# A change to a kernel

A Trainium2 kernel in raw Bass. Each change is traced through the code before it is run; then its result is given, and at the end why.

## The inputs

From the reference program:

~~~python
kernel_name = 'mk_sandwich_d1_jaxref_r8_8b87e7'
~~~

The reference program's inputs, by name, type and shape:

~~~text
L0_attn_hidden_states: float32 [2, 512, 512]
L0_attn_Wq_a: float32 [512, 192]
L0_attn_q_a_ln_w: float32 [192]
L0_attn_Wq_b: float32 [192, 6144]
L0_attn_Wkv_a: float32 [512, 128]
L0_attn_kv_a_ln_w: float32 [64]
L0_attn_Wkv_b: float32 [64, 8192]
L0_attn_Wo: float32 [4096, 512]
L0_ffn_w1q: float32 [1376, 128]
L0_ffn_a1: float32 [2, 512]
L0_ffn_b1: float32 [1376, 2]
L0_ffn_w3q: float32 [1376, 128]
L0_ffn_a3: float32 [2, 512]
L0_ffn_b3: float32 [1376, 2]
L0_ffn_w2q: float32 [512, 344]
L0_ffn_a2: float32 [2, 1376]
L0_ffn_b2: float32 [512, 2]
~~~

## The kernel

This version passes the check below. Parts that the changes do not touch are left out, as marked.

~~~python
import concourse.bass as bass
from concourse import mybir
import numpy as np
F32 = mybir.dt.float32
F32R = mybir.dt.float32r
ALU = mybir.AluOpType
ACT = mybir.ActivationFunctionType
AX = mybir.AxisListType
P = 128
BATCH, SEQ, D = 2, 512, 512
TOK = BATCH * SEQ
TB = TOK // P
QB = SEQ // P
DC = D // P
H, PAIRS = 32, 16
RQ, RKV = 192, 64
NOPE, ROPE, VD = 128, 64, 128
HR = ROPE // 2
LAT = RQ + RKV + ROPE
SCALE = float(NOPE + ROPE) ** -0.5
LN_EPS, RMS_EPS = 1e-5, 1e-6
BIG = 3.0e38
XB = 5
YB = (0, 1, 4)
TQ = (4, XB)
UNITS = 2 * QB
PU = BATCH * UNITS
HID, RANK = 1376, 2
FOLD = 4
W2C = HID // FOLD
RT = (W2C + P - 1) // P
RROWS = [min(P, W2C - P * r) for r in range(RT)]
SQ_COLS = 2 * 2 * P + 2 * RKV + 2 * 2 * ROPE
SV_COLS = 2 * RKV + 2 * D
LORA_SCALE = 0.5
CST_BYTES = 4 * (3 * SEQ + 8)
class Semaphores(dict):
    __getattr__ = dict.__getitem__
class Map:
    def __init__(self, nc, start, end):
        self.nc, self.at, self.end = nc, start, end
    def take(self, name, shape, dt=F32):
        t = self.nc.alloc_sbuf_tensor_at(name, shape, dt, offset=self.at)
        self.at += (4 * int(np.prod(shape[1:])) + 31) // 32 * 32
        assert self.at <= self.end, (name, self.at, self.end)
        return t
def build(nc, x_d, wa_d, lnw_d, cst_d, kcs_d, sq_d, sv_d, w13_d, bs_d, a13_d, a2_d, w2_d, b2_d, out_d):
    wvo_d = nc.dram_tensor("wvo_scratch", [PAIRS, P, D], F32, kind="Internal").ap()
# ... lines 49 to 54 left out
    ot = keep.take("ot", [P, TB, PAIRS, P])
    late = keep.at
    mask = cst[:, 0:SEQ]
    cos1 = cst[:, SEQ:2 * SEQ]
    sin1 = cst[:, 2 * SEQ:3 * SEQ]
    eps = keep_eps
    eps_ln, eps_rms = eps[:, 0:1], eps[:, 1:2]
    att = Map(nc, late, top)
    ql_hi = att.take("ql_hi", [P, 2, TOK], F32R)
    ql_lo = att.take("ql_lo", [P, 2, TOK], F32R)
    sq = att.take("sq", [P, SQ_COLS])
    w1_hi = att.take("w1_hi", [P, 2, P], F32R)
    w1_lo = att.take("w1_lo", [P, 2, P], F32R)
    w2 = att.take("w2", [P, 2, P], F32R)
    kt_hi = att.take("kt_hi", [P, TOK], F32R)
    kt_lo = att.take("kt_lo", [P, TOK], F32R)
    kvn = att.take("kvn", [P, TB, P])
    sv = att.take("sv", [P, SV_COLS])
    qt_hi = att.take("qt_hi", [P, BATCH, 2, SEQ], F32R)
    qt_lo = att.take("qt_lo", [P, BATCH, 2, SEQ], F32R)
    small = att.take("small", [P, 64])
    qrot = att.take("qrot", [P, 2, SEQ])
    qswp = att.take("qswp", [P, 2, SEQ])
    ss = att.take("ss", [P, 2, SEQ])
    pr = att.take("pr", [P, 4, SEQ])
    rb = att.take("rb", [P, QB, 2, RKV])
    rsb = att.take("rsb", [P, SEQ])
    vs = att.take("vs", [P, D])
    pt = att.take("pt", [P, 2, 2, QB, SEQ])
    negmax = small[:, 0:8]
    rsum = small[:, 8:24]
    rinv = small[:, 24:32]
    fir = Map(nc, start + 4 * P + 32 + CST_BYTES, late)
    xa = fir.take("xa", [P, TB, D])
    xn = fir.take("xn", [P, TB, D])
    xt_hi = fir.take("xt_hi", [P, 4, DC, P], F32R)
    xt_lo = fir.take("xt_lo", [P, 4, DC, P], F32R)
    qn = fir.take("qn", [P, TB, 2 * P])
    fi2 = Map(nc, att.at, top)
    wa = fi2.take("wa", [P, DC, LAT])
    wa_hi = fi2.take("wa_hi", [P, DC, LAT], F32R)
# ... lines 96 to 102 left out
    pro = Map(nc, late, top - 4 * 2 * PAIRS * D)
    wv_raw = pro.take("wv_raw", [P, 3, 2, D])
    o_s = pro.take("o_s", [P, 2, 2, PAIRS // 2, P], F32R)
    x1 = pro.take("x1", [P, TB, D])
# ... lines 107 to 114 left out
    st2 = pro.take("st2", [P, 16])
    wv = Map(nc, top - 4 * 2 * PAIRS * D, top).take("wv", [P, PAIRS, 2, D], F32R)
    bs = nc.alloc_sbuf_tensor_at("bs", [96, HID], F32, offset=start + 4 * P + 32)
    ffn = Map(nc, start + 4 * P + 32 + CST_BYTES, late)
# ... lines 119 to 131 left out
    fs_hi = ff2.take("fs_hi", [P, 2, RT, SEQ], F32R)
    fs_lo = ff2.take("fs_lo", [P, 2, RT, SEQ], F32R)
    ff3 = Map(nc, late, late + 28 * 1024)
    wd = ff3.take("wd", [P, RT, D])
    wd_hi = ff3.take("wd_hi", [P, RT, D], F32R)
    wd_lo = ff3.take("wd_lo", [P, RT, D], F32R)
    z2 = ff3.take("z2", [P, 2, D])
    yo = ff3.take("yo", [P, 2, D])
    st3 = ff3.take("st3", [P, 2, 16])
    bank = [nc.alloc_psum_tensor(f"bank{i}", [P, 512], F32) for i in range(8)]
    def turned(u):
        return 2 if u < TB - 1 else 0
    def product(t):
        return t % 2 if t else 6
    def sems(phase, words):
        return Semaphores((n, nc.alloc_semaphore(f"{phase}_{n}")) for n in words.split())
    f = sems("first", """eps_set table_set stats_made_raw ident_zero ident_made wa_in lnw_in cst_in kcs_in stats_made std_made rstd_made xn_made
        x_turned xt_hi_made xt_split wa_hi_made wa_split lat_made squares_summed std_rms_made rstd_rms_made
        qn_made krot_parts kvn_made qk_turned qk_hi_made qk_split""")
    x_in = [nc.alloc_semaphore(f"x_in{t}") for t in range(TB)]
    a = sems("attention", """sq_in sv_in wq_made wq_hi_made wq_split q_made q_rotated pe_added qt_hi_made qt_split
        s_made s_masked exp_made p_turned p_moved o_made rinv_made rb_made r_made r_moved o_scaled
        wvo_made wvo_moved wvo_out""")
    c = sems("projection", """rstd2_made xn2_made wv_in0 wv_in1 wv_in2 wv_hi_made wv_split o_hi_made o_split o_used x1_in w13_in bs_in a13_in
        dve_step act_step std1_made z_made std2_made fold_made y_turned xt2_moved xf_moved lp_made lp_hi_made lp_split""")
    g = sems("forward", """wd_in b2_in a2_in w_hi_made w_split xf_hi_made xf_split bs_hi_made bs_split bs_fixed wd_hi_made wd_split
        gate_made up_made silu_made gu_made la_made fold_added fs_hi_made fs_split l2_hi_made l2_split
        b2_hi_made b2_lo_made b2_split y_made moments_raw moments_made std_made rstd_made shift_made z_made out_made
        out_sent0 out_sent1""")
    xb = x_d.rearrange("b (t p) d -> (b t) p d", p=P)
    ob = out_d.rearrange("b (t p) d -> (b t) p d", p=P)
    block = nc.Block()
    with block:
        @block.sync
        def _(sp):
            sp.dma_start(xa[:, 0, :], xb[0]).then_inc(x_in[0], 16)
# ... lines 168 to 174 left out
                sp.dma_start(xa[:, t, :], xb[t]).then_inc(x_in[t], 16)
            sp.dma_start(cst[:, :], cst_d).then_inc(f.cst_in, 16)
            sp.dma_start(sv[:, :], sv_d[0]).then_inc(a.sv_in, 16)
            with nc.sync.Fori(0, PAIRS - 1) as p:
                sp.wait_ge(a.wq_split, p + 1)
                sp.dma_start(sq[:, :], sq_d[bass.ds(p + 1, 1)].rearrange("a p n -> p (a n)")).then_inc(a.sq_in, 16)
                sp.wait_ge(a.wvo_made, p + 1)
                sp.dma_start(sv[:, :], sv_d[bass.ds(p + 1, 1)].rearrange("a p n -> p (a n)")).then_inc(a.sv_in, 16)
                sp.wait_ge(a.wvo_moved, p + 1)
                sp.dma_start(wvo_d[bass.ds(p, 1)].rearrange("a p n -> p (a n)"), vs[:, :]).then_inc(a.wvo_out, 16)
            sp.wait_ge(a.q_made, 4 * PAIRS)
            for k in range(PAIRS // 2):
                if k == 3:
                    sp.wait_ge(a.wvo_moved, PAIRS)
                    sp.dma_start(wvo_d[PAIRS - 1], vs[:, :]).then_inc(a.wvo_out, 16)
                if k >= 3:
                    sp.wait_ge(c.wv_split, k - 2)
                if k == PAIRS // 2 - 1:
                    sp.wait_ge(a.wvo_out, 16 * PAIRS)
                sp.dma_start(wv_raw[:, k % 3, :, :], wvo_d[2 * k:2 * k + 2].rearrange("a p n -> p a n"))\
                  .then_inc((c.wv_in0, c.wv_in1, c.wv_in2)[k % 3], 16)
            sp.wait_ge(a.o_scaled, 2 * PAIRS)
            sp.dma_start(x1[:, :, :], xb.rearrange("t p d -> p t d")).then_inc(c.x1_in, 16)
            sp.dma_start(w13[:, :, :], w13_d).then_inc(c.w13_in, 16)
            sp.dma_start(a13[:, :, :], a13_d).then_inc(c.a13_in, 16)
            sp.dma_start(bs[:, :], bs_d).then_inc(c.bs_in, 16)
            sp.wait_ge(c.o_used, 2 * TB)
            sp.dma_start(a2[:, :, :, :], a2_d).then_inc(g.a2_in, 16)
            sp.dma_start(wd[:, :, :], w2_d).then_inc(g.wd_in, 16)
# ... lines 204 to 210 left out
        def _(pool):
# ... lines 212 to 215 left out
            for k in range(DC):
                pool.wait_ge(f.wa_hi_made, k + 1)
                nc.gpsimd.tensor_tensor(wa_lo[:, k, :], wa[:, k, :], wa_hi[:, k, :].bitcast(F32), ALU.subtract)\
                  .then_inc(f.wa_split, 1)
            def add_rotated(gi, h, spread_before=None):
                if spread_before is not None:
                    pool.wait_ge(a.rb_made, spread_before)
                pool.wait_ge(a.q_rotated, gi + 1)
                nc.gpsimd.tensor_tensor(qrot[RKV:P, h, :], qrot[RKV:P, h, :], qswp[RKV:P, h, :], ALU.add)\
                  .then_inc(a.pe_added, 1)
            def spread(m, added, first=False):
                pool.wait_ge(a.pe_added, added)
                pool.wait_ge(a.rinv_made, m + 1)
                if not first:
                    pool.wait_ge(a.r_made, m)
                pool.wait_ge(f.kcs_in, 16)
                nc.gpsimd.tensor_copy(rb[:, :, :, :],
                                      rinv.rearrange("p (h i) -> p i h", h=2).unsqueeze(3).to_broadcast([P, QB, 2, RKV]))\
                  .then_inc(a.rb_made, 1)
            def body(p, first=False, last=False):
                for h in range(2):
                    add_rotated(4 * p + 2 + h, h, 2 * p if h == 0 and not first else None)
                spread(2 * p, 4 * p + 4, first)
                if not last:
                    for h in range(2):
                        add_rotated(4 * p + 4 + h, h, 2 * p + 1 if h == 0 else None)
                spread(2 * p + 1, 4 * p + (4 if last else 6))
# ... lines 243 to 248 left out
            for hf in range(2):
                for r in range(RT):
                    n = RROWS[r]
                    for k in range(1, FOLD):
# ... lines 253 to 256 left out
                        nc.gpsimd.tensor_tensor(fs[0:n, hf, r, :], gu[0:n, at(0), :] if k == 1 else fs[0:n, hf, r, :],
                                                gu[0:n, at(k), :], ALU.add).then_inc(g.fold_added, 1)
        @block.scalar
        def _(act):
            def lat_view(t):
                return bank[2 + t % 2]
            def weights_hi(w, first=False):
                act.wait_ge(a.wq_made, w + 1)
                if not first:
                    act.wait_ge(a.q_made, 4 * w)
                pv = bank[XB][:, 0:4 * RKV].rearrange("p (k h n) -> p k h n", k=2, h=2)
                rv = sq[:, SQ_COLS - 4 * ROPE:SQ_COLS].rearrange("p (k h n) -> p k h n", k=2, h=2)
                nc.scalar.activation(w1_hi[:, :, 0:RKV], pv[:, 0], ACT.Copy)
                nc.scalar.activation(w1_hi[:, :, RKV:P], rv[:, 0], ACT.Copy)
                nc.scalar.activation(w2[:, :, 0:RKV], pv[:, 1], ACT.Copy)
                nc.scalar.activation(w2[:, :, RKV:P], rv[:, 1], ACT.Copy).then_inc(a.wq_hi_made, 1)
            def query_hi(gi, b, h, s_done=None):
                act.wait_ge(a.pe_added, gi + 1)
                if s_done is not None:
                    act.wait_ge(a.s_made, s_done)
                nc.scalar.activation(qt_hi[:, b, h, :], qrot[:, h, :], ACT.Copy).then_inc(a.qt_hi_made, 1)
            def exponent(U, k, s_first=False, old=None):
                n = P * (k % QB + 1)
                act.wait_ge(a.s_masked, U + 1)
                if not s_first:
                    act.wait_ge(a.p_turned, U - 3)
                if old is not None:
                    act.wait_ge(a.rinv_made, old)
                nc.scalar.activation(pr[:, k % 4, 0:n], ss[:, k % 2, 0:n], ACT.Exp, bias=negmax[:, k % 8:k % 8 + 1],
                                     scale=-1.0, accum_out=rsum[:, k:k + 1]).then_inc(a.exp_made, 1)
            def move_p(U, k, old=None):
                i, h, b = k % QB, k // QB % 2, k // UNITS
                act.wait_ge(a.p_turned, U + 1)
                if old is not None:
                    act.wait_ge(a.o_made, old)
                nc.scalar.activation(pt[:, b, h, 0:i + 1, i * P:(i + 1) * P],
                                     bank[2 + k % 2][:, 0:(i + 1) * P].rearrange("p (j q) -> p j q", q=P),
                                     ACT.Copy).then_inc(a.p_moved, 1)
            def move_r(m, first=False):
                act.wait_ge(a.r_made, m + 1)
                if not first:
                    act.wait_ge(a.o_scaled, m)
                nc.scalar.activation(rsb[:, :], bank[XB][:, :], ACT.Copy).then_inc(a.r_moved, 1)
            def split_weights(k):
                act.wait_ge((c.wv_in0, c.wv_in1, c.wv_in2)[k % 3], 16 * (k // 3 + 1))
                for q in (2 * k, 2 * k + 1):
                    last = nc.scalar.activation(wv[:, PAIRS - 1 - q, 0, :], wv_raw[:, k % 3, q % 2, :], ACT.Copy)
                last.then_inc(c.wv_hi_made, 1)
            def split_output(t, hh):
                if t:
                    act.wait_ge(c.o_used, 2 * t + hh - 1)
                if hh:
                    act.wait_ge(a.o_scaled, 2 * PAIRS - (1 if t < QB else 0))
                nc.scalar.activation(o_s[:, hh, 0, :, :], ot[:, t, 8 * hh:8 * hh + 8, :], ACT.Copy)\
                  .then_inc(c.o_hi_made, 1)
            def lora_hi(u):
                act.wait_ge(c.lp_made, u + 1)
                nc.scalar.activation(lg[0:96, u * P:(u + 1) * P], bank[4][0:96, 0:P], ACT.Copy,
                                     scale=cst[0:96, 3 * SEQ:3 * SEQ + 1])
                nc.scalar.activation(lu[0:96, u * P:(u + 1) * P], bank[4][0:96, 0:P], ACT.Copy,
                                     scale=cst[0:96, 3 * SEQ + 1:3 * SEQ + 2]).then_inc(c.lp_hi_made, 1)
            def move_turned(u):
                act.wait_ge(c.y_turned, u + 1)
                if u:
                    act.wait_ge(c.lp_made, u)
                nc.scalar.activation(xn2t[:, :, :], bank[turned(u)][:, :].rearrange("p (c n) -> p c n", c=DC), ACT.Copy)
                nc.scalar.activation(xft[:, u * P:(u + 1) * P], bank[3][:, 0:P], ACT.Copy).then_inc(c.xt2_moved, 1)
            def body(p, first=False, last=False):
                for k in range(PU):
                    if last and k == 7:
                        split_output(0, 0)
                    move_p(PU * p + k, k, 2 * p - 1 + k // UNITS if k % UNITS == 0 and not first else None)
                    n = k + 2
                    if n < PU:
                        exponent(PU * p + n, n, first and n < 4, 2 * p if n == UNITS and not first else None)
                    elif not last:
                        exponent(PU * p + n, n - PU, False, 2 * p + 1 if n == PU else None)
                    if k == 1 and not last:
                        weights_hi(p + 1)
                    if k in (2, 4):
                        h = (k - 2) // 2
                        query_hi(4 * p + 2 + h, 1, h, None if first else PU * (p - 1) + UNITS + QB * (h + 1))
                    if k in (10, 12) and not last:
                        h = (k - 10) // 2
                        query_hi(4 * p + 4 + h, 0, h, PU * p + QB * (h + 1))
                    if k == 5 and not first:
                        move_r(2 * p - 1)
                    if k == 12:
                        move_r(2 * p, first)
                    if k == 9:
                        act.wait_ge(a.wvo_made, p + 1)
                        if not first:
                            act.wait_ge(a.wvo_out, 16 * p)
                        nc.scalar.activation(vs[:, :], bank[XB][:, :], ACT.Copy).then_inc(a.wvo_moved, 1)
            act.wait_ge(f.eps_set, 1)
            nc.scalar.activation(eps[:, 2:3], eps_ln, ACT.Sqrt).then_inc(f.table_set, 1)
            def deviation(t):
                act.wait_ge(f.stats_made, t + 1)
                nc.scalar.activation(st1[:, t, 8:9], st1[:, t, 7:8], ACT.Sqrt, bias=eps_ln).then_inc(f.std_made, 1)
            deviation(0)
            for t in range(TB + 4):
                if 0 <= t - 1 < TB:
# ... lines 359 to 362 left out
                    nc.scalar.activation(xt_hi[:, u % 4, :, :], bank[u % 2][:, :].rearrange("p (c n) -> p c n", c=DC),
                                         ACT.Copy).then_inc(f.xt_hi_made, 1)
                if 0 <= t - 3 < TB:
                    u = t - 3
# ... lines 367 to 374 left out
                if 0 <= t - 4 < TB:
# ... lines 376 to 378 left out
                    nc.scalar.activation(ql_hi[:, :, u * P:(u + 1) * P],
                                         tq[:, 0:2 * P].rearrange("p (c n) -> p c n", c=2), ACT.Copy)
                    nc.scalar.activation(kt_hi[:, u * P:(u + 1) * P], tq[:, 2 * P:3 * P], ACT.Copy)\
                      .then_inc(f.qk_hi_made, 1)
                if t == 0:
                    act.wait_ge(f.wa_in, 16)
                    for k in range(DC):
                        nc.scalar.activation(wa_hi[:, k, :], wa[:, k, :], ACT.Copy).then_inc(f.wa_hi_made, 1)
                if t + 1 < TB:
                    deviation(t + 1)
                if t == 4:
                    weights_hi(0, first=True)
                if t in (TB + 2, TB + 3):
                    query_hi(t - TB - 2, 0, t - TB - 2)
            exponent(0, 0, True)
            exponent(1, 1, True)
            body(0, first=True)
            with nc.scalar.Fori(1, PAIRS - 1) as p:
                body(p)
            body(PAIRS - 1, last=True)
            split_output(0, 1)
            act.wait_ge(a.o_made, 2 * PAIRS)
            split_weights(3)
            move_r(2 * PAIRS - 1)
            for k in range(4, PAIRS // 2):
                if k == PAIRS // 2 - 1:
                    act.wait_ge(a.o_scaled, 2 * PAIRS)
                split_weights(k)
            for t in range(TB + 1):
                if 0 < t < TB:
                    split_output(t, 1)
                if 0 <= t - 3 < TB - 2:
                    lora_hi(t - 3)
                if 0 <= t - 2 < TB - 1:
                    u = t - 2
                    move_turned(u)
                if 0 <= t - 1 < TB:
                    u = t - 1
                    act.wait_ge(c.dve_step, 7 * u + 2)
                    nc.scalar.activation(st2[:, 8:9], st2[:, 7:8], ACT.Sqrt, bias=eps_ln).then_inc(c.std1_made, 1)
# ... lines 419 to 425 left out
                if t + 1 < TB:
                    split_output(t + 1, 0)
                if t == 4:
                    act.wait_ge(c.o_used, 6)
                    act.wait_ge(c.o_split, 6)
                    act.wait_ge(c.w13_in, 16)
                if t in (4, 5):
                    nc.scalar.activation(w13_hi[:, t - 4, :], w13[:, t - 4, :], ACT.Copy).then_inc(g.w_hi_made, 1)
                if t == 6:
                    act.wait_ge(c.o_split, 10)
                    act.wait_ge(c.bs_in, 16)
                    nc.scalar.activation(bs_s[:, :], bs[:, :], ACT.Copy).then_inc(g.bs_hi_made, 1)
                    nc.scalar.activation(xf_hi[:, 0:SEQ], xft[:, 0:SEQ], ACT.Copy).then_inc(g.xf_hi_made, 1)
            def down_hi(hf, r):
                n = RROWS[r]
                act.wait_ge(g.fold_added, 3 * (3 * hf + r + 1))
                nc.scalar.activation(fs_hi[0:n, hf, r, :], fs[0:n, hf, r, :], ACT.Copy).then_inc(g.fs_hi_made, 1)
            def lora_down_hi(hf):
                act.wait_ge(g.la_made, RT * (hf + 1))
                nc.scalar.activation(l2[:, hf, :], bank[3][:, :], ACT.Copy, scale=LORA_SCALE).then_inc(g.l2_hi_made, 1)
            for hf in range(2):
                for n in range(12):
# ... lines 448 to 457 left out
                    if G == 3:
                        lora_hi(TB - 1)
                        nc.scalar.activation(xf_hi[:, SEQ:TOK], xft[:, SEQ:TOK], ACT.Copy).then_inc(g.xf_hi_made, 1)
                    if G == 5:
                        act.wait_ge(g.wd_in, 16)
                        nc.scalar.activation(wd_hi[:, :, :], wd[:, :, :], ACT.Copy).then_inc(g.wd_hi_made, 1)
                    if n in (7, 11):
                        down_hi(hf, n // FOLD - 1)
# ... lines 466 to 469 left out
                    if G == 7:
                        act.wait_ge(g.b2_in, 16)
                        nc.scalar.activation(b2_s[:, :], b2[:, :], ACT.Copy).then_inc(g.b2_hi_made, 1)
            down_hi(1, RT - 1)
            lora_down_hi(1)
# ... lines 475 to 482 left out
        def _(dve):
            def weights_lo(w):
                dve.wait_ge(a.wq_hi_made, w + 1)
                pv = bank[XB][:, 0:4 * RKV].rearrange("p (k h n) -> p k h n", k=2, h=2)
                rv = sq[:, SQ_COLS - 4 * ROPE:SQ_COLS].rearrange("p (k h n) -> p k h n", k=2, h=2)
                for cols, src in ((slice(0, RKV), pv), (slice(RKV, P), rv)):
                    nc.vector.tensor_tensor(w1_lo[:, :, cols], src[:, 0], w1_hi[:, :, cols].bitcast(F32), ALU.subtract)
                    last = nc.vector.tensor_tensor(w2[64:P, :, cols], src[64:P, 1], w2[64:P, :, cols].bitcast(F32),
                                                   ALU.subtract)
                last.then_inc(a.wq_split, 1)
            def rotate_swapped(gi, h, first=False):
                dve.wait_ge(a.q_made, gi + 1)
                if not first:
                    dve.wait_ge(a.pe_added, gi - 1)
                G = bank[6 + h]
                nc.vector.tensor_tensor(qswp[64:96, h, :], G[96:128, :], sin1[96:128, :], ALU.mult)
                nc.vector.tensor_tensor(qswp[96:128, h, :], G[64:96, :], sin1[64:96, :], ALU.mult)
            def rotate_own(gi, h, first=False):
                if not first:
                    dve.wait_ge(a.qt_split, gi - 1)
                nc.vector.tensor_tensor(qrot[:, h, :], bank[6 + h][:, :], cos1, ALU.mult).then_inc(a.q_rotated, 1)
            def query_lo(gi, b, h):
                dve.wait_ge(a.qt_hi_made, gi + 1)
                nc.vector.tensor_tensor(qt_lo[:, b, h, :], qrot[:, h, :], qt_hi[:, b, h, :].bitcast(F32), ALU.subtract)\
                  .then_inc(a.qt_split, 1)
            def mask_and_max(U, k, first=False):
                n = P * (k % QB + 1)
                dve.wait_ge(a.s_made, U + 1)
                if not first:
                    dve.wait_ge(a.exp_made, U - 1)
                dve.wait_ge(f.cst_in, 16)
                nc.vector.tensor_tensor_reduce(out=ss[:, k % 2, 0:n], in0=bank[k % 2][:, 0:n], in1=mask[:, SEQ - n:SEQ],
                                               scale=-SCALE, scalar=3.4e38, op0=ALU.add, op1=ALU.min,
                                               accum_out=negmax[:, k % 8:k % 8 + 1]).then_inc(a.s_masked, 1)
            def invert(m, b, first=False):
                dve.wait_ge(a.exp_made, UNITS * (m + 1))
                if not first:
                    dve.wait_ge(a.rb_made, m)
                nc.vector.reciprocal(rinv, rsum[:, UNITS * b:UNITS * (b + 1)]).then_inc(a.rinv_made, 1)
            def scale_o(m, p, b):
                dve.wait_ge(a.r_moved, m + 1)
                dve.wait_ge(a.o_made, m + 1)
                nc.vector.tensor_tensor(ot[:, b * QB:(b + 1) * QB, bass.ds(p, 1), :].rearrange("p t a n -> p t (a n)"),
                                        bank[4][:, :].rearrange("p (t n) -> p t n", t=QB),
                                        rsb[:, :].rearrange("p (t n) -> p t n", t=QB), ALU.mult).then_inc(a.o_scaled, 1)
            def split_weights(k):
                if k < 3:
                    dve.wait_ge((c.wv_in0, c.wv_in1, c.wv_in2)[k], 16)
                    for q in (2 * k, 2 * k + 1):
                        last = nc.vector.tensor_copy(wv[:, PAIRS - 1 - q, 0, :], wv_raw[:, k, q % 2, :])
                    last.then_inc(c.wv_hi_made, 1)
                dve.wait_ge(c.wv_hi_made, k + 1)
                for q in (2 * k, 2 * k + 1):
                    last = nc.vector.tensor_tensor(wv[:, PAIRS - 1 - q, 1, :], wv_raw[:, k % 3, q % 2, :],
                                                   wv[:, PAIRS - 1 - q, 0, :].bitcast(F32), ALU.subtract)
                last.then_inc(c.wv_split, 1)
            def split_output(t, hh):
                dve.wait_ge(c.o_hi_made, 2 * t + hh + 1)
                nc.vector.tensor_tensor(o_s[:, hh, 1, :, :], ot[:, t, 8 * hh:8 * hh + 8, :],
                                        o_s[:, hh, 0, :, :].bitcast(F32), ALU.subtract).then_inc(c.o_split, 1)
            def lora_lo(u):
                dve.wait_ge(c.lp_hi_made, u + 1)
                for k, l in enumerate((lg, lu)):
                    last = nc.vector.scalar_tensor_tensor(l[64:96, u * P:(u + 1) * P], bank[4][64:96, 0:P],
                                                          cst[64:96, 3 * SEQ + k:3 * SEQ + k + 1],
                                                          l[64:96, u * P:(u + 1) * P].bitcast(F32),
                                                          ALU.mult, ALU.subtract)
                last.then_inc(c.lp_split, 1)
            def body(p, first=False, last=False):
                for k in range(PU):
                    if last and k in (7, 9, 10):
                        split_weights((7, 9, 10).index(k))
                    if last and k == 8:
                        split_output(0, 0)
                    n = k + 2
                    if n < PU or not last:
                        mask_and_max(PU * p + n, n % PU)
                    if k == 2 and not last:
                        weights_lo(p + 1)
                    b, r, gi = (1, k, 4 * p + 2) if k < UNITS else (0, k - UNITS, 4 * p + 4)
                    if k < UNITS or not last:
                        if r == 1:
                            rotate_swapped(gi + 1, 1)
                        if r in (0, 2):
                            rotate_own(gi + r // 2, r // 2)
                        if r in (3, 5):
                            query_lo(gi + r // 2 - 1, b, r // 2 - 1)
                        if r == 7 and not last:
                            rotate_swapped(gi + 2, 0)
                    if k == 6 and not first:
                        scale_o(2 * p - 1, p - 1, 1)
                    if k == 13:
                        scale_o(2 * p, p, 0)
                    if k == 7:
                        invert(2 * p, 0, first)
                    if k == 15:
                        invert(2 * p + 1, 1)
            nc.vector.memset(eps_ln, LN_EPS)
            nc.vector.memset(eps_rms, RMS_EPS).then_inc(f.eps_set, 1)
            def moments(t):
                dve.wait_ge(x_in[t], 16)
                nc.vector.bn_stats(st1[:, t, 0:6], xa[:, t, :]).then_inc(f.stats_made_raw, 1)
                dve.wait_ge(f.stats_made_raw, t + 1)
                nc.vector.bn_aggr(st1[:, t, 6:8], st1[:, t, 0:6]).then_inc(f.stats_made, 1)
            def normalise(t):
                dve.wait_ge(f.std_made, t + 1)
                nc.vector.reciprocal(st1[:, t, 9:10], st1[:, t, 8:9]).then_inc(f.rstd_made, 1)
                dve.wait_ge(f.rstd_made, t + 1)
                nc.vector.tensor_scalar(xn[:, t, :], xa[:, t, :], st1[:, t, 6:7], st1[:, t, 9:10],
                                        ALU.subtract, ALU.mult).then_inc(f.xn_made, 1)
            moments(0)
            for t in range(TB + 4):
                if 0 <= t - 2 < TB:
                    u = t - 2
                    dve.wait_ge(f.xt_hi_made, u + 1)
                    nc.vector.tensor_tensor(xt_lo[:, u % 4, :, :], bank[u % 2][:, :].rearrange("p (c n) -> p c n", c=DC),
                                            xt_hi[:, u % 4, :, :].bitcast(F32), ALU.subtract).then_inc(f.xt_split, 1)
                if 0 <= t - 3 < TB:
                    u = t - 3
# ... lines 602 to 628 left out
                if 0 <= t - 4 < TB:
# ... lines 630 to 632 left out
                    nc.vector.tensor_tensor(ql_lo[:, :, u * P:(u + 1) * P],
                                            tq[:, 0:2 * P].rearrange("p (c n) -> p c n", c=2),
                                            ql_hi[:, :, u * P:(u + 1) * P].bitcast(F32), ALU.subtract)
                    nc.vector.tensor_tensor(kt_lo[:, u * P:(u + 1) * P], tq[:, 2 * P:3 * P],
                                            kt_hi[:, u * P:(u + 1) * P].bitcast(F32), ALU.subtract)\
                      .then_inc(f.qk_split, 1)
                if t == TB:
                    dve.wait_ge(f.cst_in, 16)
                if t in (TB, TB + 1):
                    rotate_swapped(t - TB, t - TB, first=True)
                    rotate_own(t - TB, t - TB, first=True)
                if t in (TB + 2, TB + 3):
                    query_lo(t - TB - 2, 0, t - TB - 2)
            mask_and_max(0, 0, first=True)
            mask_and_max(1, 1, first=True)
            rotate_swapped(2, 0)
            body(0, first=True)
            with nc.vector.Fori(1, PAIRS - 1) as p:
                body(p)
            body(PAIRS - 1, last=True)
            split_output(0, 1)
            split_weights(3)
            scale_o(2 * PAIRS - 1, PAIRS - 1, 1)
            steps = [0]
            def step(ins, sem):
                steps[0] += 1
                ins.then_inc(sem, 1)
                dve.wait_ge(sem, steps[0])
            def statistics(st, src, sem):
                step(nc.vector.bn_stats(st[:, 0:6], src), sem)
                step(nc.vector.bn_aggr(st[:, 6:8], st[:, 0:6]), sem)
            for k in range(4, PAIRS // 2):
                split_weights(k)
            for t in range(TB + 1):
                if 0 <= t - 1 < TB:
                    dve.wait_ge(c.o_used, 2 * t)
                    statistics(st2, bank[product(t - 1)][:, :], c.dve_step)
                if 0 < t < TB:
                    split_output(t, 1)
                if 0 <= t - 3 < TB - 2:
                    lora_lo(t - 3)
                if 0 <= t - 1 < TB:
                    u = t - 1
                    dve.wait_ge(c.std1_made, u + 1)
                    step(nc.vector.reciprocal(st2[:, 9:10], st2[:, 8:9]), c.dve_step)
# ... lines 678 to 680 left out
                    if u == 0:
                        dve.wait_ge(c.x1_in, 16)
                    step(nc.vector.tensor_tensor(x1[:, u, :], x1[:, u, :], xn2[:, :], ALU.add), c.dve_step)
                    statistics(st2, x1[:, u, :], c.dve_step)
                    dve.wait_ge(c.std2_made, u + 1)
                    nc.vector.reciprocal(st2[:, 11:12], st2[:, 8:9]).then_inc(c.rstd2_made, 1)
                    dve.wait_ge(c.rstd2_made, u + 1)
                    nc.vector.tensor_scalar(xn2[:, :], x1[:, u, :], st2[:, 6:7], st2[:, 11:12],
                                            ALU.subtract, ALU.mult).then_inc(c.xn2_made, 1)
                    dve.wait_ge(c.xn2_made, u + 1)
                    if u:
                        dve.wait_ge(c.y_turned, u)
                    nc.vector.tensor_reduce(fold[:, :], xn2[:, :].rearrange("p (c n) -> p n c", c=DC), AX.X, ALU.add)\
                      .then_inc(c.fold_made, 1)
                if t + 1 < TB:
                    split_output(t + 1, 0)
                if t in (4, 5):
                    dve.wait_ge(g.w_hi_made, t - 3)
                    nc.vector.tensor_tensor(w13_lo[:, t - 4, :], w13[:, t - 4, :], w13_hi[:, t - 4, :].bitcast(F32),
                                            ALU.subtract).then_inc(g.w_split, 1)
                if t == 6:
                    dve.wait_ge(g.bs_hi_made, 1)
                    nc.vector.tensor_tensor(bs_s[32:64, :], bs[32:64, :], bs_s[32:64, :].bitcast(F32), ALU.subtract)\
                      .then_inc(g.bs_split, 1)
                    dve.wait_ge(g.xf_hi_made, 1)
                    nc.vector.tensor_tensor(xf_lo[:, 0:SEQ], xft[:, 0:SEQ], xf_hi[:, 0:SEQ].bitcast(F32), ALU.subtract)\
                      .then_inc(g.xf_split, 1)
            def down_lo(hf, r):
                n = RROWS[r]
                dve.wait_ge(g.fs_hi_made, 3 * hf + r + 1)
                nc.vector.tensor_tensor(fs_lo[0:n, hf, r, :], fs[0:n, hf, r, :], fs_hi[0:n, hf, r, :].bitcast(F32),
                                        ALU.subtract).then_inc(g.fs_split, 1)
            def lora_down_lo(hf):
                dve.wait_ge(g.l2_hi_made, hf + 1)
                nc.vector.scalar_tensor_tensor(l2[:, hf, :], bank[3][:, :], cst[:, 3 * SEQ + 2:3 * SEQ + 3],
                                               l2[:, hf, :].bitcast(F32), ALU.mult, ALU.subtract).then_inc(g.l2_split, 1)
            for hf in range(2):
                for n in range(12):
# ... lines 719 to 728 left out
                    if G == 3:
                        lora_lo(TB - 1)
                        dve.wait_ge(g.xf_hi_made, 2)
                        nc.vector.tensor_tensor(xf_lo[:, SEQ:TOK], xft[:, SEQ:TOK], xf_hi[:, SEQ:TOK].bitcast(F32),
                                                ALU.subtract).then_inc(g.xf_split, 1)
                    if G == 6:
                        dve.wait_ge(g.wd_hi_made, 1)
# ... lines 736 to 776 left out
        def _(pe):
            def three(out, w_hi, w_lo, x_hi, x_lo, start, stop):
                nc.tensor.matmul(out, w_hi, x_hi, start=start, stop=False)
                nc.tensor.matmul(out, w_hi, x_lo, start=False, stop=False)
                return nc.tensor.matmul(out, w_lo, x_hi, start=False, stop=stop)
            def absorb_query(w):
                pe.wait_ge(a.sq_in, 16 * (w + 1))
                for k in range(2):
                    for h in range(2):
                        last = nc.tensor.matmul(bank[XB][:, (2 * k + h) * RKV:(2 * k + h + 1) * RKV],
                                                sq[:, (2 * h + k) * P:(2 * h + k + 1) * P],
                                                sq[:, 4 * P + h * RKV:4 * P + (h + 1) * RKV], start=True, stop=True)
                last.then_inc(a.wq_made, 1)
            def query(gi, b, h, w=None, first=False):
                if w is not None:
                    pe.wait_ge(a.wq_split, w + 1)
                if not first:
                    pe.wait_ge(a.q_rotated, gi - 1)
                out, tok = bank[6 + h][:, :], slice(b * SEQ, (b + 1) * SEQ)
                three(out, w1_hi[:, h, :], w1_lo[:, h, :], ql_hi[:, 0, tok], ql_lo[:, 0, tok], True, False)
                nc.tensor.matmul(out, w2[:, h, :], ql_hi[:, 1, tok], start=False, stop=False)
                nc.tensor.matmul(out, w2[:, h, :], ql_lo[:, 1, tok], start=False, stop=True).then_inc(a.q_made, 1)
            def scores(U, k, gi, first=False):
                i, h, b = k % QB, k // QB % 2, k // UNITS
                if i == 0:
                    pe.wait_ge(a.qt_split, gi + 1)
                if not first:
                    pe.wait_ge(a.s_masked, U - 1)
                keys = slice(b * SEQ, b * SEQ + (i + 1) * P)
                three(bank[k % 2][:, 0:(i + 1) * P], qt_hi[:, b, h, i * P:(i + 1) * P], qt_lo[:, b, h, i * P:(i + 1) * P],
                      kt_hi[:, keys], kt_lo[:, keys], True, True).then_inc(a.s_made, 1)
            def turn_p(U, k, first=False):
                pe.wait_ge(a.exp_made, U + 1)
                if not first:
                    pe.wait_ge(a.p_moved, U - 1)
                for j in range(k % QB + 1):
                    last = nc.tensor.transpose(bank[2 + k % 2][:, j * P:(j + 1) * P], pr[:, k % 4, j * P:(j + 1) * P],
                                               ident[:, :])
                last.then_inc(a.p_turned, 1)
            def output(m, b, js, first=False):
                if 0 in js:
                    pe.wait_ge(a.p_moved, UNITS * (m + 1))
                    if not first:
                        pe.wait_ge(a.o_scaled, m)
                for j in js:
                    for h in range(2):
                        last = nc.tensor.matmul(bank[4][RKV * h:RKV * (h + 1), j * P:SEQ], kvn[:, QB * b + j, 0:RKV],
                                                pt[:, b, h, j, j * P:SEQ], start=(j == 0), stop=(j == QB - 1),
                                                skip_group_check=True)
                if QB - 1 in js:
                    last.then_inc(a.o_made, 1)
            def turn_r(m):
                pe.wait_ge(a.rb_made, m + 1)
                for i in range(QB):
                    last = nc.tensor.transpose(bank[XB][:, i * P:(i + 1) * P], rb[:, i, :, :].rearrange("p h n -> p (h n)"),
                                               ident[:, :])
                last.then_inc(a.r_made, 1)
            def absorb_output(p):
                pe.wait_ge(a.sv_in, 16 * (p + 1))
                for h in range(2):
                    last = nc.tensor.matmul(bank[XB][RKV * h:RKV * (h + 1), :], sv[:, h * RKV:(h + 1) * RKV],
                                            sv[:, 2 * RKV + h * D:2 * RKV + (h + 1) * D], start=True, stop=True)
                last.then_inc(a.wvo_made, 1)
            def project(t, hh, ks=range(PAIRS // 2)):
                pe.wait_ge(c.o_split, 2 * t + hh + 1)
                if t >= 2 and hh == 0:
                    pe.wait_ge(c.z_made, t - 1)
                for k in ks:
                    q = 8 * hh + k
                    if t == 0 and k % 2 == 0:
                        pe.wait_ge(c.wv_split, q // 2 + 1)
                    last = three(bank[product(t)][:, :], o_s[:, hh, 0, k, :], o_s[:, hh, 1, k, :],
                                 wv[:, PAIRS - 1 - q, 0, :], wv[:, PAIRS - 1 - q, 1, :], q == 0, q == PAIRS - 1)
                if PAIRS // 2 - 1 in ks:
                    last.then_inc(c.o_used, 1)
            def body(p, first=False, last=False):
                for k in range(PU):
                    n = k + 2
                    if n < PU:
                        scores(PU * p + n, n, 4 * p + n // QB)
                    elif not last:
                        scores(PU * p + n, n - PU, 4 * p + 4)
                    if k == 0 and not last:
                        if not first:
                            pe.wait_ge(a.r_moved, 2 * p - 1)
                        absorb_query(p + 1)
                    if k == 1 and not first:
                        output(2 * p - 1, 1, [0])
                    if k == 2 and not first:
                        output(2 * p - 1, 1, [1, 2, 3])
                    if k == 4 and not first:
                        if last:
                            pe.wait_ge(a.r_moved, 2 * p - 1)
                        else:
                            pe.wait_ge(a.wq_split, p + 2)
                        turn_r(2 * p - 1)
                    if k == 8:
                        if first:
                            pe.wait_ge(a.wq_split, p + 2)
                        else:
                            pe.wait_ge(a.r_moved, 2 * p)
                        absorb_output(p)
                    if k in (6, 7) and not last:
                        query(4 * p + 4 + k - 6, 0, k - 6, p + 1)
                    if k == 9:
                        output(2 * p, 0, [0], first)
                    if k == 10:
                        output(2 * p, 0, [1, 2, 3])
                    if last and k in (11, 12, 13, 14, 15):
                        project(0, 0, {11: (0,), 12: (1,), 13: (2,), 14: (3,), 15: (4, 5)}[k])
                    if k == 11:
                        pe.wait_ge(a.wvo_moved, p + 1)
                        turn_r(2 * p)
                    if k in (14, 15) and not last:
                        query(4 * p + 6 + k - 14, 1, k - 14)
                    turn_p(PU * p + k, k, first and k < 2)
            pe.wait_ge(f.ident_made, 1)
            for t in range(TB + 4):
                if 0 <= t - 1 < TB:
                    u = t - 1
                    pe.wait_ge(f.xn_made, u + 1)
                    if u >= 2:
# ... lines 899 to 942 left out
            def turn_y(u):
                pe.wait_ge(c.fold_made, u + 1)
                if u:
                    pe.wait_ge(c.xt2_moved, u)
                for k in range(DC):
                    nc.tensor.transpose(bank[turned(u)][:, k * P:(k + 1) * P], xn2[:, k * P:(k + 1) * P], ident[:, :])
                nc.tensor.transpose(bank[3][:, 0:P], fold[:, :], ident[:, :]).then_inc(c.y_turned, 1)
            def lora_latents(u):
                pe.wait_ge(c.xt2_moved, u + 1)
                if u:
                    pe.wait_ge(c.lp_split, u)
                else:
                    pe.wait_ge(c.a13_in, 16)
                for k in range(DC):
                    last = nc.tensor.matmul(bank[4][0:96, 0:P], a13[:, k, :], xn2t[:, k, :], start=(k == 0), stop=(k == DC - 1))
                last.then_inc(c.lp_made, 1)
# ... lines 959 to 969 left out
            def gate_or_up(which, G, n, hf):
                r, k = n // FOLD, n % FOLD
                rows, j, tok = RROWS[r], k * W2C + r * P, slice(hf * SEQ, (hf + 1) * SEQ)
                out = bank[5 + G % 2 if which == 0 else (7, 2)[G % 2]][0:rows, :]
                three(out, w13_hi[:, which, j:j + rows], w13_lo[:, which, j:j + rows], xf_hi[:, tok], xf_lo[:, tok],
                      True, False)
                return nc.tensor.matmul(out, bs_s[:, j:j + rows], (lg, lu)[which][0:96, tok], start=False, stop=True)
            def lora_down(hf, r):
                G, rows = 12 * hf + 4 * r, RROWS[r]
                pe.wait_ge(g.a2_in, 16)
                pe.wait_ge(g.gu_made, G + 4)
                if hf and r == 0:
                    pe.wait_ge(g.l2_split, 1)
                for k in range(FOLD):
                    last = nc.tensor.matmul(bank[3][32 * k:32 * k + 32, :], a2[0:rows, r, k, :], gu[0:rows, (G + k) % 8, :],
                                            start=(r == 0), stop=(r == RT - 1), tile_position=(0, 32 * k),
                                            skip_group_check=True)
                last.then_inc(g.la_made, 1)
# ... lines 988 to 990 left out
            for hf in range(2):
                for n in range(12):
                    G = 12 * hf + n
# ... lines 994 to 1030 left out
def kernel(**inputs):
    import concourse.bacc as bacc
    from concourse.bass_utils import run_bass_kernel_spmd
    I = {k.removeprefix("L0_"): np.asarray(v) for k, v in inputs.items()}
# ... lines 1035 to 1037 left out
    def put(shape, *parts):
        a = np.zeros(shape, f32)
        for at, v in parts:
            a[at] = v
        return a
# ... lines 1043 to 1089 left out
    args = [nc.dram_tensor(k, v.shape, F32, kind="ExternalInput").ap() for k, v in arrays.items()]
    out = nc.dram_tensor("out", x.shape, F32, kind="ExternalOutput").ap()
# ... lines 1092 to 1095 left out
~~~

## The check

Each version is built for the chip and then run in the instruction-level simulator with its race detector on. The run must end, and the outputs must be finite and agree with the reference within bounds. A version can fail by a data race, a semaphore race, a deadlock, NaN or inf, wrong values, a read of memory that it has not written, or a refusal by the build. The simulator fills memory that was never written with NaN and refuses most reads of bytes that still belong to an earlier tile.

## Change 1, to the kernel above

~~~diff
--- before.py
+++ after.py
@@ -80,6 +80,7 @@
     rb = att.take("rb", [P, QB, 2, RKV])
     rsb = att.take("rsb", [P, SEQ])
     vs = att.take("vs", [P, D])
+    att.at += 32
     pt = att.take("pt", [P, 2, 2, QB, SEQ])
     negmax = small[:, 0:8]
     rsum = small[:, 8:24]
@@ -141,6 +142,8 @@
     bank = [nc.alloc_psum_tensor(f"bank{i}", [P, 512], F32) for i in range(8)]
     def turned(u):
         return 2 if u < TB - 1 else 0
+    def slot(q):
+        return (15, 14, 13, 12, 11, 10, 5, 4, 3, 2, 9, 8, 7, 6, 1, 0)[q]
     def product(t):
         return t % 2 if t else 6
     def sems(phase, words):
@@ -184,11 +187,11 @@
                 sp.dma_start(wvo_d[bass.ds(p, 1)].rearrange("a p n -> p (a n)"), vs[:, :]).then_inc(a.wvo_out, 16)
             sp.wait_ge(a.q_made, 4 * PAIRS)
             for k in range(PAIRS // 2):
-                if k == 3:
+                if k == 4:
                     sp.wait_ge(a.wvo_moved, PAIRS)
                     sp.dma_start(wvo_d[PAIRS - 1], vs[:, :]).then_inc(a.wvo_out, 16)
                 if k >= 3:
-                    sp.wait_ge(c.wv_split, k - 2)
+                    sp.wait_ge(c.wv_split, 2 * (k - 2))
                 if k == PAIRS // 2 - 1:
                     sp.wait_ge(a.wvo_out, 16 * PAIRS)
                 sp.dma_start(wv_raw[:, k % 3, :, :], wvo_d[2 * k:2 * k + 2].rearrange("a p n -> p a n"))\
@@ -297,11 +300,10 @@
                 if not first:
                     act.wait_ge(a.o_scaled, m)
                 nc.scalar.activation(rsb[:, :], bank[XB][:, :], ACT.Copy).then_inc(a.r_moved, 1)
-            def split_weights(k):
-                act.wait_ge((c.wv_in0, c.wv_in1, c.wv_in2)[k % 3], 16 * (k // 3 + 1))
-                for q in (2 * k, 2 * k + 1):
-                    last = nc.scalar.activation(wv[:, PAIRS - 1 - q, 0, :], wv_raw[:, k % 3, q % 2, :], ACT.Copy)
-                last.then_inc(c.wv_hi_made, 1)
+            def split_weights(q):
+                act.wait_ge((c.wv_in0, c.wv_in1, c.wv_in2)[q // 2 % 3], 16 * (q // 6 + 1))
+                nc.scalar.activation(wv[:, slot(q), 0, :], wv_raw[:, q // 2 % 3, q % 2, :], ACT.Copy)\
+                  .then_inc(c.wv_hi_made, 1)
             def split_output(t, hh):
                 if t:
                     act.wait_ge(c.o_used, 2 * t + hh - 1)
@@ -323,8 +325,12 @@
                 nc.scalar.activation(xft[:, u * P:(u + 1) * P], bank[3][:, 0:P], ACT.Copy).then_inc(c.xt2_moved, 1)
             def body(p, first=False, last=False):
                 for k in range(PU):
-                    if last and k == 7:
+                    if last and k == 6:
                         split_output(0, 0)
+                    if last and k in (13, 14):
+                        if k == 13:
+                            act.wait_ge(a.o_made, 2 * PAIRS - 1)
+                        split_weights(k - 7)
                     move_p(PU * p + k, k, 2 * p - 1 + k // UNITS if k % UNITS == 0 and not first else None)
                     n = k + 2
                     if n < PU:
@@ -396,14 +402,16 @@
             with nc.scalar.Fori(1, PAIRS - 1) as p:
                 body(p)
             body(PAIRS - 1, last=True)
+            split_weights(8)
+            split_weights(9)
             split_output(0, 1)
-            act.wait_ge(a.o_made, 2 * PAIRS)
-            split_weights(3)
             move_r(2 * PAIRS - 1)
-            for k in range(4, PAIRS // 2):
-                if k == PAIRS // 2 - 1:
+            for q in range(10, PAIRS):
+                if q == 10:
+                    act.wait_ge(a.o_made, 2 * PAIRS)
+                if q == 14:
                     act.wait_ge(a.o_scaled, 2 * PAIRS)
-                split_weights(k)
+                split_weights(q)
             for t in range(TB + 1):
                 if 0 < t < TB:
                     split_output(t, 1)
@@ -525,17 +533,14 @@
                 nc.vector.tensor_tensor(ot[:, b * QB:(b + 1) * QB, bass.ds(p, 1), :].rearrange("p t a n -> p t (a n)"),
                                         bank[4][:, :].rearrange("p (t n) -> p t n", t=QB),
                                         rsb[:, :].rearrange("p (t n) -> p t n", t=QB), ALU.mult).then_inc(a.o_scaled, 1)
-            def split_weights(k):
-                if k < 3:
-                    dve.wait_ge((c.wv_in0, c.wv_in1, c.wv_in2)[k], 16)
-                    for q in (2 * k, 2 * k + 1):
-                        last = nc.vector.tensor_copy(wv[:, PAIRS - 1 - q, 0, :], wv_raw[:, k, q % 2, :])
-                    last.then_inc(c.wv_hi_made, 1)
-                dve.wait_ge(c.wv_hi_made, k + 1)
-                for q in (2 * k, 2 * k + 1):
-                    last = nc.vector.tensor_tensor(wv[:, PAIRS - 1 - q, 1, :], wv_raw[:, k % 3, q % 2, :],
-                                                   wv[:, PAIRS - 1 - q, 0, :].bitcast(F32), ALU.subtract)
-                last.then_inc(c.wv_split, 1)
+            def split_weights(q):
+                raw = wv_raw[:, q // 2 % 3, q % 2, :]
+                if q < 6:
+                    dve.wait_ge((c.wv_in0, c.wv_in1, c.wv_in2)[q // 2], 16)
+                    nc.vector.tensor_copy(wv[:, slot(q), 0, :], raw).then_inc(c.wv_hi_made, 1)
+                dve.wait_ge(c.wv_hi_made, q + 1)
+                nc.vector.tensor_tensor(wv[:, slot(q), 1, :], raw, wv[:, slot(q), 0, :].bitcast(F32), ALU.subtract)\
+                  .then_inc(c.wv_split, 1)
             def split_output(t, hh):
                 dve.wait_ge(c.o_hi_made, 2 * t + hh + 1)
                 nc.vector.tensor_tensor(o_s[:, hh, 1, :, :], ot[:, t, 8 * hh:8 * hh + 8, :],
@@ -550,13 +555,13 @@
                 last.then_inc(c.lp_split, 1)
             def body(p, first=False, last=False):
                 for k in range(PU):
-                    if last and k in (7, 9, 10):
-                        split_weights((7, 9, 10).index(k))
-                    if last and k == 8:
-                        split_output(0, 0)
                     n = k + 2
                     if n < PU or not last:
                         mask_and_max(PU * p + n, n % PU)
+                    if last and k == 7:
+                        split_output(0, 0)
+                    if last and k >= 8:
+                        split_weights(k - 8)
                     if k == 2 and not last:
                         weights_lo(p + 1)
                     b, r, gi = (1, k, 4 * p + 2) if k < UNITS else (0, k - UNITS, 4 * p + 4)
@@ -650,8 +655,9 @@
             with nc.vector.Fori(1, PAIRS - 1) as p:
                 body(p)
             body(PAIRS - 1, last=True)
+            split_weights(8)
+            split_weights(9)
             split_output(0, 1)
-            split_weights(3)
             scale_o(2 * PAIRS - 1, PAIRS - 1, 1)
             steps = [0]
             def step(ins, sem):
@@ -661,8 +667,8 @@
             def statistics(st, src, sem):
                 step(nc.vector.bn_stats(st[:, 0:6], src), sem)
                 step(nc.vector.bn_aggr(st[:, 6:8], st[:, 0:6]), sem)
-            for k in range(4, PAIRS // 2):
-                split_weights(k)
+            for q in range(10, PAIRS):
+                split_weights(q)
             for t in range(TB + 1):
                 if 0 <= t - 1 < TB:
                     dve.wait_ge(c.o_used, 2 * t)
@@ -843,10 +849,10 @@
                     pe.wait_ge(c.z_made, t - 1)
                 for k in ks:
                     q = 8 * hh + k
-                    if t == 0 and k % 2 == 0:
-                        pe.wait_ge(c.wv_split, q // 2 + 1)
+                    if t == 0:
+                        pe.wait_ge(c.wv_split, q + 1)
                     last = three(bank[product(t)][:, :], o_s[:, hh, 0, k, :], o_s[:, hh, 1, k, :],
-                                 wv[:, PAIRS - 1 - q, 0, :], wv[:, PAIRS - 1 - q, 1, :], q == 0, q == PAIRS - 1)
+                                 wv[:, slot(q), 0, :], wv[:, slot(q), 1, :], q == 0, q == PAIRS - 1)
                 if PAIRS // 2 - 1 in ks:
                     last.then_inc(c.o_used, 1)
             def body(p, first=False, last=False):
@@ -883,7 +889,7 @@
                     if k == 10:
                         output(2 * p, 0, [1, 2, 3])
                     if last and k in (11, 12, 13, 14, 15):
-                        project(0, 0, {11: (0,), 12: (1,), 13: (2,), 14: (3,), 15: (4, 5)}[k])
+                        project(0, 0, {11: (0,), 12: (1,), 13: (2,), 14: (3, 4), 15: (5,)}[k])
                     if k == 11:
                         pe.wait_ge(a.wvo_moved, p + 1)
                         turn_r(2 * p)
~~~

### Trace

1. Hunks in order.
- `att.at += 32` shifts `pt`, and with it `fi2`.
- `slot(q)` is a new map from head to `wv` slot.
- SP: the row 15 store moves from k=3 to k=4, and the reload wait becomes `2 * (k - 2)` on `c.wv_split`.
- ACT `split_weights` now takes one head and increments `c.wv_hi_made` per head.
- ACT last body: `split_output(0, 0)` at k=6, heads 6 and 7 at k=13 and 14 behind `a.o_made`.
- ACT tail: heads 8 and 9 first, then `split_output(0, 1)`, `move_r(31)`, heads 10 to 15.
- DVE `split_weights` per head, with `c.wv_split` per head; the last body runs head k-8 from k=8, after the mask.
- DVE tail reordered to match.
- PE `project` waits `q + 1` and reads `slot(q)`; the k=14/15 groups become (3, 4) and (5,).

2. Does `slot` cover `wv` once each? The values are 15..10, 5..2, 9..6, 1, 0, which is 16 distinct slots. The ACT write, the DVE write and read, and the PE read all use it. The map closes.

3. Where do the slots lie? A slot is 2·512·4 = 4096 bytes, and `wv` is 65536 bytes ending at `top`. From `late`, the att buffers before `pt` sum to 83200 bytes, so `pt` now starts at late+83232 and its b=0 half is 16384 bytes. Heads 6 to 9 take slots 2 to 5, which are wv+8192 to wv+24576, also 16384 bytes. The pad evidently aligns those two ranges, but `top` is in left-out lines (49 to 54), so the alignment is not decided here. The room for the shifted `fi2` cannot be formed either.

4. Does ACT overwrite `pt` b=0 too early, if the alignment holds? At k=13 it waits `act.wait_ge(a.o_made, 2 * PAIRS - 1)`, which is 31. The 31st increment is `output(30, 0, [1, 2, 3])`, PE at k=10, the last reader of b=0. From k=8 on, `move_p` has b = k // 8 = 1. Heads 10 to 13 take slots 9 to 6 behind `o_made` 32; heads 14 and 15 take slots 1 and 0 behind `o_scaled` 32. These overwrites are ordered.

5. Is `split_output(0, 0)` at k=6 too early? `o_s` hh=0 lies at late+12288..20480, over `ql_lo`, `sq` and 512 bytes of `w1_hi`. The query readers end with gi 63. ACT at k=4 runs `query_hi(63)`, which waits `pe_added` 64; that needs `q_rotated` 64, hence `q_made` 64. So k=6 is still late enough. DVE at k=7 waits `o_hi_made` 1, which ACT k=6 gives without a wait of its own.

6. Are the staging buffers and the row order right? At k=3, SP waits `wv_split` 2, so heads 0 and 1 are finished with buffer 0; at k=4 it waits 4, at k=7 it waits 10. ACT waits: head 6 buffer 0 at 32; head 8 buffer 1 at 32; head 12 buffer 0 at 48; head 14 buffer 1 at 48. Each matches the load count. Row 15 is still stored before the `wvo_out` wait at k=7, which covers rows 14 and 15.

7. Is there a cycle? ACT k=13 needs the k=3 load, which needs DVE heads 0 and 1 (DVE k=8, 9). DVE k=9 needs the exponent of unit 9, from ACT k=7. DVE head 6 at k=14 needs ACT k=13, and head 7 at k=15 needs ACT k=14. PE k=14 needs `wv_split` 5, from DVE k=12. SP k=4 needs `wvo_moved` 16, from ACT k=9. Nothing points back among the printed lines; the PE tail is left out.

8. `c.wv_hi_made` has two incrementers: DVE for `q < 6` and ACT for heads 6 and up. DVE waits `dve.wait_ge(c.wv_hi_made, q + 1)`. Can ACT's increment for head 6 arrive before DVE's copies of heads 4 and 5 have counted? Before the change, ACT's first split came after its whole last body, whose `exponent` of unit 15 waits on DVE's mask at k=13, issued behind all three DVE splits (k=7, 9, 10). That ordered them.

9. In the new order, DVE runs head 4 at k=12 after mask 14, and head 5 at k=13 after mask 15. ACT runs head 6 at the top of k=13, before `move_p` 13 and before `exponent` of unit 15. Its latest tie to DVE through masks is `exponent` of unit 14 at k=12, waiting for mask 14, which DVE issues before head 4.

10. Do ACT's other waits cover heads 4 and 5?
- `wv_in0` at 32 needs the SP k=3 load, which only needs `wv_split` 2.
- `o_made` 31 is PE k=10, before any `project`.
- `move_r(30)` at ACT k=12 waits `r_made` 31, from `turn_r(30)` at PE k=11. Ahead of it stands `project(0, 0, (0,))`, which needs `o_split` 1 and `wv_split` 1.
- `exponent` of unit 14 needs `p_turned` through unit 10.
- `o_scaled` 30 is older still; `scale_o(30)` comes after head 5 in DVE's k=13, but ACT does not wait for it until `split_output(0, 1)`.

None requires `wv_split` 5 or 6, or `hi_made` 5 or 6.

11. Concrete counts: after heads 0 to 3, `c.wv_hi_made` is 4. DVE issues the head 4 copy and waits for 5. ACT can finish head 6 and raise it to 5 first, or the same can happen with head 5: five DVE increments plus ACT's make 6. Then the wait passes while the DVE copy into `wv[:, slot(q), 0, :]` may be unfinished, and the subtract reads that hi half. The Trainium skill (VectorE page) states that the DRAIN does not make a same-engine read after write safe without a semaphore, so the wait matters and queue order does not rescue it. The wait can be met by different increments.

12. How close in time? Once mask 14 is done, ACT has an exponent, possibly `move_r(30)` and the head 6 copy ahead; DVE has a copy and a subtract for head 4, then mask 15 and head 5. The two streams run side by side there, so the overlap is realistic rather than remote.

13. `c.wv_split` has only DVE as incrementer, and PE waits per head, so that path is sound.

14. Weighing: slot map, buffers, `pt` reuse and waits hold as far as printed; the exact `top` remains open. The leading fault is the shared `c.wv_hi_made`: ACT's head 6 increment is unordered with DVE's waits for heads 4 and 5. The unordered read it permits is a consequence of that. The forecast is that the race detector reports a semaphore race.

Verdict before the run: it fails with a semaphore race (chance of passing: 12 in 100).

### Result

The version failed with a semaphore race.

~~~text
SemaphoreRace: Activation (I-853) increments semaphore 165:projection_wv_hi_made from 5 to 6 and is not ordered after DVE (I-1793)'s wait for it >= 5, which can be met by DVE (I-1791) (incremented it to 5) and also by this update: on hardware the wait may pass after either.
~~~

## Trying a fix

Steps 8 to 11 found this fault. Activation I-853 is head 6's increment of `c.wv_hi_made`, here from 5 to 6; DVE I-1793 is head 4's wait for 5, met by DVE's own copy, I-1791. Separate counts for the two writers remove it without delaying ACT.

~~~diff
--- before.py
+++ after.py
@@ -156,5 +156,5 @@
         s_made s_masked exp_made p_turned p_moved o_made rinv_made rb_made r_made r_moved o_scaled
         wvo_made wvo_moved wvo_out""")
-    c = sems("projection", """rstd2_made xn2_made wv_in0 wv_in1 wv_in2 wv_hi_made wv_split o_hi_made o_split o_used x1_in w13_in bs_in a13_in
+    c = sems("projection", """rstd2_made xn2_made wv_in0 wv_in1 wv_in2 wv_copied wv_hi_made wv_split o_hi_made o_split o_used x1_in w13_in bs_in a13_in
         dve_step act_step std1_made z_made std2_made fold_made y_turned xt2_moved xf_moved lp_made lp_hi_made lp_split""")
     g = sems("forward", """wd_in b2_in a2_in w_hi_made w_split xf_hi_made xf_split bs_hi_made bs_split bs_fixed wd_hi_made wd_split
@@ -538,6 +538,8 @@
                 if q < 6:
                     dve.wait_ge((c.wv_in0, c.wv_in1, c.wv_in2)[q // 2], 16)
-                    nc.vector.tensor_copy(wv[:, slot(q), 0, :], raw).then_inc(c.wv_hi_made, 1)
-                dve.wait_ge(c.wv_hi_made, q + 1)
+                    nc.vector.tensor_copy(wv[:, slot(q), 0, :], raw).then_inc(c.wv_copied, 1)
+                    dve.wait_ge(c.wv_copied, q + 1)
+                else:
+                    dve.wait_ge(c.wv_hi_made, q - 5)
                 nc.vector.tensor_tensor(wv[:, slot(q), 1, :], raw, wv[:, slot(q), 0, :].bitcast(F32), ALU.subtract)\
                   .then_inc(c.wv_split, 1)
~~~

DVE alone raises `c.wv_copied` to 6 and waits for each copy. ACT alone raises `c.wv_hi_made` to 10; heads 6 to 15 wait for 1 to 10, and ACT's later increments follow those already counted. The patch needs one more semaphore, which should fit. The remaining risks are a left-out line that uses the old count and a second fault behind this one; the printed buffer reuse and load counts appear ordered, so passing is likely. Chance of passing: 86 in 100.

The patched version passed the check.

The pass confirms that separate counts remove the reported race, and that the printed waits and the new semaphore bring no fault the check can see; the patched version was not run on a chip. The patch cures the fault: each wait now counts one engine's increments. It keeps the per-head splits and the reordering, adds no wait to ACT, and costs one semaphore. The printed lines show no second place to mend.

## Why change 1 failed

An increment that a wait does not count has to be ordered after the wait, or after the increments that it counted. The message reports that head 6's increment is not ordered after head 4's wait; nothing orders it after DVE's copy of head 4 either. Before the change, the exponent of unit 15 in ACT's last body gave that order, as step 8 shows. A chip may be harmed (not run): the Trainium skill's VectorE page says a same-engine read after write can see stale data without a semaphore.

The trace in hindsight. Steps 8 to 11 decided it, and they hold: the old order through the mask of unit 15, the last tie now at the mask of unit 14, and a count of 4 that either engine can raise to 5. Step 10 does not list `move_p` 12, but that adds only PE's wait for `wv_split` 2 and leaves the conclusion standing. Step 3 left `top` open, step 7 the unseen PE tail, and step 12 guessed at timing. The patched version keeps the layout, the reordering and the other waits and passed, so the simulator accepts them; that settles nothing about the chip.

To carry over. When a change moves one engine's increments earlier on a semaphore that a second engine also increments, check for each wait on it, whichever engine waits, that those of the other engine's increments which it is not meant to count are ordered after it, or after the increments it counts; otherwise add the missing order, or give each producer its own semaphore.
